# A change to a kernel

A Trainium2 kernel in raw Bass. Each change is traced through the code before it is run; then its result is given, and at the end why.

## The inputs

From the reference program:

~~~python
kernel_name = 'mk_gnn_resnorm_d2_gnn_r32_0ab05b'
~~~

The reference program's inputs, by name, type and shape:

~~~text
x: float32 [50000, 128]
src: int32 [50000]
dst: int32 [50000]
L0_gnn_W: float32 [128, 128]
L0_gnn_Wres: float32 [128, 128]
L0_gnn_gamma: float32 [128]
L0_gnn_beta: float32 [128]
L1_gnn_W_enc: float32 [128, 128]
L1_gnn_b_enc: float32 [128]
L1_gnn_msg_W1: float32 [2, 128, 256]
L1_gnn_msg_b1: float32 [2, 128]
L1_gnn_msg_W2: float32 [2, 128, 128]
L1_gnn_msg_b2: float32 [2, 128]
L1_gnn_upd_W: float32 [2, 128, 256]
L1_gnn_upd_b: float32 [2, 128]
L1_gnn_ln_g: float32 [2, 128]
L1_gnn_ln_b: float32 [2, 128]
L1_gnn_W_out: float32 [128, 128]
L1_gnn_b_out: float32 [128]
~~~

## The kernel

This version passes the check below. Parts that the changes do not touch are left out, as marked.

~~~python
from contextlib import ExitStack
import concourse.bass as bass
from concourse import mybir
F32, F16, I32 = mybir.dt.float32, mybir.dt.float16, mybir.dt.int32
ALU, ACT, AX = mybir.AluOpType, mybir.ActivationFunctionType, mybir.AxisListType
P = 128
N, E, D, L = 50000, 50000, 128, 2
J = 4
CH = P * J
NC = -(-N // CH)
NPAD = NC * CH
LAST = (N - (NC - 1) * CH) // J
COLS = NC * J
TP = 392
EFULL = E // TP
EREST = E - EFULL * TP
ESPLIT = EFULL // 16 * 16
SG = 8
SNG = TP // SG
HI, HP, LO = 25, 32, 16
QT = TP // 4
NCHUNK = TP // J
S = 2 * TP
NB = S // 4
RE = 64
# ... lines 26 to 31 stand in the diff
W = P + J
EW = -(-NCHUNK // 3)
EPS = 1e-5
class Mem:
    def semaphore(self, nc, name):
        self.sems.append(nc.alloc_semaphore(self.tag + name))
        return self.sems[-1]
def chunk(table, c):
    return table[bass.ds(c * CH, CH), :].rearrange("(p j) d -> p (j d)", j=J)
def chunk_rows(table, c):
    if is_last(c):
        return table[c * CH:N, :].rearrange("(p j) d -> p (j d)", j=J)
    return chunk(table, c)
def each_chunk(eng, ring, body):
    turns = (NC - 1) // ring
    for b in range(ring):
        body(b, b, 0)
    with eng.Fori(1, turns) as i:
        for b in range(ring):
            body(i * ring + b, b, i)
    for c in range(turns * ring, NC):
# ... lines 53 to 55 left out
def is_last(c):
    return isinstance(c, int) and c == NC - 1
def parts(c):
    return LAST if is_last(c) else P
def slot_uses(ring, b):
    return len(range(b, NC, ring))
# ... lines 62 to 65 left out
def rank_stage(nc, m, a):
    with ExitStack() as ctx:
        sem = lambda n: m.semaphore(nc, n)
        sb = lambda n, s, d=F32: ctx.enter_context(nc.sbuf_tensor(m.tag + n, s, d))
        pb = lambda n, k: ctx.enter_context(nc.psum_tensor(m.tag + n, [P, k, 512], F32))
# ... lines 71 to 75 left out
        eq, before, above = sb("eq", [P, P]), sb("before", [P, P]), sb("above", [P, P])
        hot_hi, hot_lo = sb("hot_hi", [P, TP, HP], F16), sb("hot_lo", [P, TP, LO], F16)
        counts, total = sb("counts", [P, LO, QT]), sb("total", [P, LO])
        cnt, run, under, over = sb("few", [P, LO]), sb("run", [P, LO]), sb("under", [P, LO]), sb("over", [P, 1])
# ... lines 80 to 89 left out
        ps_big, ps_t, ps_r = pb("ps_big", 4), pb("ps_t", 2), pb("ps_r", 2)
        s_pad, s_edges, s_iota, s_const, s_chain = sem("s_pad"), sem("s_edges"), sem("s_iota"), sem("s_const"), sem("s_chain")
        s_digit, s_cnt, s_total, s_masked, s_wide, s_row, s_base = (sem(n) for n in (
            "s_digit", "s_cnt", "s_total", "s_masked", "s_wide", "s_row", "s_base"))
        s_turn, s_turned, s_eq, s_same, s_rank, s_pick, s_pos = (sem(n) for n in ("s_turn", "s_turned", "s_eq", "s_same", "s_rank", "s_pick", "s_pos"))
        s_w, s_hot, s_counted, s_root = sem("s_w"), sem("s_hot"), sem("s_counted"), sem("s_root")
        with nc.Block() as block:
# ... lines 97 to 108 left out
            def _(pool):
# ... lines 110 to 117 left out
                nc.gpsimd.affine_select(out=m.ident[:], in_=ones[:], compare_op=ALU.is_equal, fill=0.0, base=0,
# ... lines 119 to 122 left out
            def _(dve):
# ... lines 124 to 147 left out
                nc.vector.tensor_copy(m.ident_h[:], m.ident[:])
# ... lines 149 to 156 left out
                link(nc.vector.tensor_scalar(it(2), it(2), J * (NC - 1), None, ALU.add))
# ... lines 158 to 189 left out
                nc.vector.tensor_copy(cnt[:], ps_r[:, 0, 0:LO])
                nc.vector.tensor_copy(under[:], ps_r[:, 0, LO:2 * LO])
                link(nc.vector.tensor_reduce(over[:], ps_r[:, 0, 2 * LO:3 * LO], AX.X, ALU.add))
                nc.vector.tensor_tensor(wide[0:HI, :, :], cnt[0:HI, :].unsqueeze(1).to_broadcast([HI, HI, LO]),
                                        m.ident[0:HI, 0:HI].unsqueeze(2).to_broadcast([HI, HI, LO]), ALU.mult).then_inc(s_wide, 1)
# ... lines 195 to 208 left out
                link(nc.vector.tensor_copy(m.cnt[:], ps_r[:, 1, 0:HI * LO]))
                nc.vector.tensor_tensor_scan(out=m.incl[:], data0=m.cnt[:], data1=m.zero_h[:, 0:1].to_broadcast([P, HI * LO]),
                                             initial=0.0, op0=ALU.add, op1=ALU.add)
                def pick(b):
# ... lines 213 to 215 left out
                    nc.vector.tensor_tensor(picked[:, b % 2, :, :], ps_r[:, b % 2, 0:P].rearrange("p (u l) -> p u l", l=LO),
# ... lines 217 to 242 left out
            def _(act):
# ... lines 244 to 251 left out
                def mask(b):
                    for k in range(2):
# ... lines 254 to 256 left out
                        nc.scalar.activation(same[:, b % 2, 4 * k:4 * k + 4, :].rearrange("p u e -> p (u e)"), ps_big[:, (2 * b + k) % 3, :],
                                             ACT.Relu).then_inc(s_same, 1)
# ... lines 259 to 266 left out
            def _(pe):
# ... lines 268 to 275 left out
                for k, mat in enumerate((eq, above, before)):
                    last = nc.tensor.matmul(ps_r[:, 0, k * LO:k * LO + LO], mat[:], total[:], start=True, stop=True)
                last.then_inc(s_masked, 1)
                pe.wait_ge(s_wide, 1)
                nc.tensor.matmul(ps_r[:, 1, 0:HI * LO], ones[0:HI, :], wide[0:HI, :, :].rearrange("p a b -> p (a b)"),
                                 start=True, stop=True).then_inc(s_row, 1)
                pe.wait_ge(s_base, 1)
                def flip(b):
                    if b >= 2:
                        pe.wait_ge(s_turned, b - 1)
                    for k in range(2):
                        t = b * SG + 4 * k
                        last = nc.tensor.matmul(ps_t[:, b % 2, k * P:(k + 1) * P],
                                                hot_hi[:, t:t + 4, :].rearrange("p u h -> p (u h)"), m.ident_h[:], start=True, stop=True)
                    last.then_inc(s_turn, 1)
# ... lines 291 to 301 left out
                def rank(b):
# ... lines 303 to 305 left out
                    for k in range(2):
                        for u in range(4):
                            t = b * SG + 4 * k + u
                            to = ps_r[:, b % 2, (4 * k + u) * LO:(4 * k + u + 1) * LO]
# ... lines 310 to 317 left out
                                                stop=b == SNG - 1 and u == SG - 1)
                    last.then_inc(s_counted, 1)
                for b in range(SNG + 2):
                    if b < SNG:
                        flip(b)
                    if 1 <= b <= SNG:
                        equal(b - 1)
                    if b >= 2:
                        rank(b - 2)
                    if 1 <= b <= SNG:
                        count(b - 1)
def place_stage(nc, m, x):
    R = 4
    with ExitStack() as ctx:
        sem = lambda n: m.semaphore(nc, n)
        sb = lambda n, s, d=F32: ctx.enter_context(nc.sbuf_tensor(m.tag + n, s, d))
        pb = lambda n: ctx.enter_context(nc.psum_tensor(m.tag + n, [P, 512], F32))
        ints = sb("ints", [P, 7, TP], I32)
# ... lines 336 to 346 stand in the diff
        with nc.Block() as block:
            @block.sync
            def _(sp):
# ... lines 350 to 360 stand in the diff
                    sp.wait_ge(s_h, c + 1)
# ... lines 362 to 374 stand in the diff
                def link(ins):
                    links[0] += 1
                    ins.then_inc(s_chain, 1)
                    dve.wait_ge(s_chain, links[0])
                def scale(c):
                    dve.wait_ge(s_x[c % R], 16 * (c // R + 1))
                    if c >= R:
                        dve.wait_ge(s_out[c % R], 16 * (c // R))
                    k = parts(c)
# ... lines 384 to 404 stand in the diff
                        t = g * SG + u
# ... lines 406 to 413 stand in the diff
                link(nc.vector.tensor_copy(it(1), ps_v2[:, 0:TP]))
                nc.vector.tensor_scalar(it(2), it(0), 5, None, ALU.arith_shift_left)
                link(nc.vector.tensor_scalar(it(4), it(1), 2048, None, ALU.add))
                nc.vector.tensor_scalar(it(5), it(4), 7, None, ALU.arith_shift_right)
                link(nc.vector.tensor_scalar(it(6), it(4), 127, None, ALU.bitwise_and))
                nc.vector.tensor_tensor(m.esrc[:], it(2), it(5), ALU.add)
                nc.vector.tensor_copy(m.elocal[:], it(6))
            @block.gpsimd
            def _(pool):
# ... lines 423 to 433 stand in the diff
                        act.wait_ge(s_put, g - 1)
                    for u in range(SG):
# ... lines 436 to 466 stand in the diff
                        first, end = g == 0 and u == 0, g == SNG - 1 and u == SG - 1
                        nc.tensor.matmul(ps_v1[:, 0:COLS], val1[:, g % 2, u, :], hot_q[:, g % 2, u, :], start=first, stop=end)
                        last = nc.tensor.matmul(ps_v2[:, 0:COLS], val2[:, g % 2, u, :], hot_q[:, g % 2, u, :], start=first, stop=end)
# ... lines 470 to 477 stand in the diff
    column = lambda v: v.rearrange("(d o) -> d o", o=1)
    row = lambda v: v.rearrange("(o d) -> o d", o=1).to_broadcast([P, D])
    loads = [(m.w0[:], a["L0_gnn_W"]), (m.wres[:], a["L0_gnn_Wres"]), (m.nat[:, 8, :], a["L1_gnn_W_out"]),
             (m.wenc[:], a["L1_gnn_W_enc"])]
    for l in range(L):
        loads += [(m.nat[:, 4 * l:4 * l + 2, :], a["L1_gnn_msg_W1"][l].rearrange("o (k i) -> o k i", k=2)),
                  (m.nat[:, 4 * l + 2:4 * l + 4, :], a["L1_gnn_upd_W"][l].rearrange("o (k i) -> o k i", k=2)),
                  (m.w2[:, l, :], a["L1_gnn_msg_W2"][l]), (col(B2 + l), column(a["L1_gnn_msg_b2"][l])),
                  (col(LG + l), column(a["L1_gnn_ln_g"][l])), (col(LB + l), column(a["L1_gnn_ln_b"][l])),
                  (m.rows[:, 2 * l, :], row(a["L1_gnn_msg_b1"][l])), (m.rows[:, 2 * l + 1, :], row(a["L1_gnn_upd_b"][l]))]
    loads += [(col(GAMMA), column(a["L0_gnn_gamma"])), (col(BETA), column(a["L0_gnn_beta"])),
              (col(BENC), column(a["L1_gnn_b_enc"])), (m.rows[:, 4, :], row(a["L1_gnn_b_out"]))]
    return loads
def plan_stage(nc, m):
    K = TP // 4
    with ExitStack() as ctx:
        sem = lambda n: m.semaphore(nc, n)
        sb = lambda n, s, d=F32: ctx.enter_context(nc.sbuf_tensor(m.tag + n, s, d))
        pb = lambda n, k: ctx.enter_context(nc.psum_tensor(m.tag + n, [P, k, 512], F32))
# ... lines 497 to 512 left out
        ps_c = pb("ps_c", 4)
        ps_s = [pb("ps_s0", 2), pb("ps_s1", 2)]
        wt, spread = sb("wt", [P, 9, P]), sb("spread", [P, 5, P])
        flat, mean = sb("flat", [S // 7, 7, P], F16), sb("mean", [P, 6, L])
        s_drel, s_flat, s_flat_t, s_d = sem("s_drel"), sem("s_flat"), sem("s_flat_t"), sem("s_d")
        ps_w = [ps_c[:, 3, :], ps_s[0][:, 0, :], ps_s[0][:, 1, :], ps_s[1][:, 0, :], ps_s[1][:, 1, :]]
        s_spread, s_t, s_c, s_m, s_k, s_row = sem("s_spread"), sem("s_t"), sem("s_c"), sem("s_m"), sem("s_k"), sem("s_row")
        s_iota, s_chain, s_cols, s_x, s_n, s_lo, s_hi, s_at, s_loc, s_full, s_rows = (
            sem(n) for n in ("s_iota", "s_chain", "s_cols", "s_x", "s_n", "s_lo", "s_hi", "s_at", "s_loc", "s_full", "s_rows"))
        halves = lambda t: t.rearrange("p (h s) -> p h s", h=2)
        with nc.Block() as block:
            @block.gpsimd
            def _(pool):
# ... lines 526 to 535 left out
                for e in range(PRE):
                    nc.gpsimd.indirect_dma_start(
                        out=m.ring[:, e * W:e * W + P], out_offset=None, in_=m.table_h[:, :],
# ... lines 539 to 541 left out
            def _(dve):
# ... lines 543 to 548 left out
                def weights():
# ... lines 550 to 553 left out
                    for k in range(9):
                        at = ps_c[:, k // 4, (k % 4) * P:(k % 4 + 1) * P]
                        if k % 4 == 2:
                            last = nc.vector.tensor_tensor(wt[:, k, :], at, m.ident[:], ALU.add)
# ... lines 558 to 608 left out
                dve.sem_inc(s_x, 1)
# ... lines 610 to 617 left out
                nc.vector.memset(m.keep[:, 0:1], 0.0)
                nc.vector.tensor_tensor(m.keep[:, 1:S], n_c[:, 1:S], n_c[:, 0:S - 1], ALU.is_equal)
# ... lines 620 to 644 left out
                table = m.steps[:].rearrange("o (b k) -> o b k", k=2)
# ... lines 646 to 649 left out
                pack(table[:, :, 0], 6, [of(7, 3)] + [of(2, j) for j in range(4)], 7)
                pack(table[:, :, 1], 5, [of(8, 3)] + [of(3, j) for j in range(4)], 7)
                nc.vector.tensor_copy(m.slots[:, 0:NB], table[:, :, 1])
# ... lines 653 to 664 left out
            def _(pe):
                for k in range(9):
                    last = nc.tensor.transpose(ps_c[:, k // 4, (k % 4) * P:(k % 4 + 1) * P], m.nat[:, k, :], m.ident[:])
# ... lines 668 to 681 left out
                for k in range(4):
                    at = slice(k * K, k * K + K)
                    to = slice(k * P, k * P + P)
                    for q, row in enumerate((sen_row[:, 1 + k * K:1 + k * K + K], sen_row[:, at], m.cnt[:, at])):
                        nc.tensor.transpose(ps_c[0:K, q, to], row, m.ident[:])
                    nc.tensor.transpose(ps_s[0][0:K, 0, to], m.incl[:, at], m.ident[:])
                    last = nc.tensor.transpose(ps_s[1][0:K, 0, to], m.elocal[:, at], m.ident[:])
                last.then_inc(s_cols, 1)
                pe.wait_ge(s_x, 1)
# ... lines 691 to 698 left out
                reduce(ps_c, lambda k: cnt_w[:, k, :], ended1).then_inc(s_hi, 1)
                for k in range(4):
                    last = nc.tensor.matmul(ps_c[:, 2, 0:NCHUNK], ones[0:K, :], full[:, k, :], start=k == 0, stop=k == 3)
                last.then_inc(s_full, 1)
                pe.wait_ge(s_at, 1)
                reduce(ps_s[0], lambda k: local_t[:, k, :], at_e).then_inc(s_loc, 1)
                pe.wait_ge(s_drel, 1)
                R = S // 7
                for k in range(7):
                    last = nc.tensor.matmul(ps_s[1][0:R, k // 4, (k % 4) * P:(k % 4 + 1) * P], m.drel[:, k * R:(k + 1) * R], m.ident_h[:],
                                            start=True, stop=True)
                last.then_inc(s_flat, 1)
            @block.scalar
            def _(act):
                R = S // 7
                act.wait_ge(s_flat, 1)
                nc.scalar.copy(flat[:, 0:4, :].rearrange("r k e -> r (k e)"), ps_s[1][0:R, 0, :]).then_inc(s_flat_t, 1)
                nc.scalar.copy(flat[:, 4:7, :].rearrange("r k e -> r (k e)"), ps_s[1][0:R, 1, 0:3 * P]).then_inc(s_flat_t, 1)
# ... lines 717 to 726 stand in the diff
        sb = lambda n, s, d=F32: ctx.enter_context(nc.sbuf_tensor(m.tag + n, s, d))
        pb = lambda n, k, b=2: ctx.enter_context(nc.psum_tensor(m.tag + n, [P, b, k], F32))
        ring, first = m.ring, PRE // 4 if degrees else 0
        q_ring = None if degrees else sb("q_ring", [P, RC * CH])
        acc = sb("acc", [P, 4 * RC * AW])
        onehot = sb("onehot", [P, HR, 4, P])
        if not degrees:
# ... lines 734 to 739 stand in the diff
        s_turned, s_pq, s_msg, s_hot, s_seg, s_gap = (sem(n) for n in ("s_turned", "s_pq", "s_msg", "s_hot", "s_seg", "s_gap"))
        s_d = [sem(f"s_d{r}") for r in range(DR)]
        s_out, s_q, s_go, s_q_first = [sem("s_out0"), sem("s_out1")], [sem("s_q0"), sem("s_q1")], sem("s_go"), sem("s_q_first")
        load = lambda eng, at: nc.values_load_multi_w_load_instructions(
            at, engines=(eng,), min_val=0, max_val=2 ** 31 - 1, skip_runtime_bounds_check_because="the table is made in range")[1]
        turn_back = lambda c: NC - 1 - c
        third = lambda words, k: (words[k // 3 % 8] >> (k % 3 * 10)) & 1023
        with nc.Block() as block:
            @block.sync
            def _(sp):
                if not degrees:
                    for c in range(RC):
                        sp.dma_start(q_ring[:, c * CH:(c + 1) * CH], chunk(table_q, turn_back(c))).then_inc(s_q[0] if c else s_q_first, 16)
                    sp.wait_ge(s_q_first, 16)
                    sp.sem_inc(s_n, 1)
                    sp.wait_ge(s_q[0], 16 * (RC - 1))
                sp.sem_inc(s_n, RC if degrees else RC - 1)
                def landed(c):
                    sp.wait_ge(s_out[c % 2], (32 if degrees else 16) * (c // 2 + 1))
                    if not degrees and c + RC < NCHUNK:
                        sp.wait_ge(s_q[c % 2], 16 * (c // 2 + 1) + (16 * (RC - 1) if c % 2 == 0 else 0))
                    sp.sem_inc(s_n, 1)
                for c in range(NCHUNK):
# ... lines 763 to 766 left out
                    if degrees:
                        sp.dma_start(agg[to * P:(to + 1) * P, :], acc[:, at * J * W:(at + 1) * J * W]).then_inc(s_out[c % 2], 16)
                        sp.dma_start(m.deg[:, 1, to * J:(to + 1) * J], acc[:, at * J * W:(at + 1) * J * W].rearrange("p (j w) -> p j w", w=W)[:, :, D],
                                     allow_slow_non_contiguous=True).then_inc(s_out[c % 2], 16)
                    else:
                        sp.dma_start(agg[to * P:(to + 1) * P, :], acc[:, at * CH:(at + 1) * CH]).then_inc(s_out[c % 2], 16)
                        if c + RC < NCHUNK:
                            sp.dma_start(q_ring[:, at * CH:(at + 1) * CH], chunk(table_q, turn_back(c + RC))).then_inc(s_q[c % 2], 16)
# ... lines 775 to 778 left out
            def _(pool):
                if degrees:
# ... lines 781 to 784 left out
                for g in range(first, NCHUNK):
                    if g >= RE // 4:
# ... lines 787 to 789 left out
                        pool.wait_ge(s_seg if degrees else s_pq, third(ends, k))
                        pool.sem_inc(s_go, 1)
                    for j in range(4):
                        e = 4 * g + j
                        nc.gpsimd.indirect_dma_start(
                            out=ring[:, e % RE * W:e % RE * W + P], out_offset=None, in_=table[:, :],
# ... lines 796 to 801 left out
            def _(dve):
                nc.vector.memset(acc[:], 0.0).then_inc(s_zero, 1)
                dve.wait_ge(s_zero, 1)
                slots = {}
                def hot(i):
                    if i >= HR:
                        dve.wait_ge(s_seg, i - HR + 1)
                    nc.vector.tensor_tensor(onehot[:, i % HR, :, :], m.iota[:, 0:P].unsqueeze(1).to_broadcast([P, 4, P]),
                                            m.drel[:, 4 * i:4 * i + 4].unsqueeze(2).to_broadcast([P, 4, P]), ALU.is_equal).then_inc(s_hot_v, 1)
                def chain(i):
                    if i % 8 == 0:
                        slots[0] = load(mybir.EngineType.DVE, m.slots[0:1, i:i + 8])
                    place = [acc[:, bass.ds(slots[0][i % 8] // (1 << (7 + 5 * j)) % 32 * AW, F)] for j in range(4)]
                    for at in place:
                        nc.vector.lower_ap(at)
                    dve.wait_ge(s_seg, i + 1)
                    for j in range(4):
                        s = 4 * i + j
                        to = place[j]
                        if s >= 1:
# ... lines 822 to 833 stand in the diff
                    dve.wait_ge(s_root, 2)
                    nc.vector.reciprocal(m.norm[:, 1, :], m.norm[:, 1, :])
# ... lines 836 to 850 stand in the diff
                    def load_drel(g):
                        if g >= DR:
                            act.wait_ge(s_turned, 2 * DB * (g - DR + 1))
                        act.dma_start(d_ring[:, g % DR, :], m.table_d[0:1, g * DB * CH:(g + 1) * DB * CH].to_broadcast([P, DB * CH])).then_inc(s_d[g % DR], 16)
                    def turn(i):
                        g = i // DB
                        if i % DB == 0:
                            if g + DR - 1 < NB // DB:
                                load_drel(g + DR - 1)
                            act.wait_ge(s_d[g % DR], 16 * (g // DR + 1))
                        if i >= QR:
                            act.wait_ge(s_pq, i - QR + 1)
                        to = turned[:, i % QR, :]
                        nc.scalar.activation(to, d_ring[:, g % DR, i % DB * CH:(i % DB + 1) * CH], ACT.Abs, bias=m.minus_lane[:]).then_inc(s_turned, 1)
                        act.wait_ge(s_turned, 2 * i + 1)
                        nc.scalar.activation(to, to, ACT.Relu, bias=m.one[:], scale=-1.0).then_inc(s_turned, 1)
                    for g in range(DR - 1):
                        load_drel(g)
                    turn(0)
                    turn(1)
                    for i in range(NB):
                        if i + 2 < NB:
                            turn(i + 2)
                        act.wait_ge(s_pq, i + 1)
                        if i >= QR:
                            act.wait_ge(s_seg, i - QR + 1)
                        nc.scalar.activation(msg[:, i % QR, :], ps_m[:, i % QR, :], ACT.Relu).then_inc(s_msg, 1)
            @block.tensor
            def _(pe):
# ... lines 880 to 893 left out
                def combine(i):
# ... lines 895 to 899 left out
                    for j in range(4):
                        to = ps_m[:, i % QR, j * P:(j + 1) * P]
                        nc.tensor.matmul(to, m.ident[:], rows[j], start=True, stop=False)
                        last = nc.tensor.matmul(to, turned[:, i % QR, j * P:(j + 1) * P], slots[j], start=False, stop=True)
                    last.then_inc(s_pq, 1)
                def segment(i):
                    pe.wait_ge(s_hot_v, i + 1)
                    pe.wait_ge(s_msg, i + 1)
                    if i >= QR:
                        pe.wait_ge(s_chain, 4 * (i - QR + 1))
                    for j in range(4):
                        last = nc.tensor.matmul(ps_a[:, i % QR, j * P:(j + 1) * P], msg[:, i % QR, j * P:(j + 1) * P], onehot[:, i % HR, j, :], start=True, stop=True)
                    last.then_inc(s_seg, 1)
                def sum_rows(i):
                    fetch(i)
                    landed, rows = due(i), addressed([row(i, j) for j in range(4)])
                    if i % SHARE == SHARE - 1:
                        pe.wait_ge(s_hot_v, i // SHARE + 1)
                    else:
                        pe.wait_ge(s_hot, i - i // SHARE + 1)
                    if i >= AR:
                        pe.wait_ge(s_chain, 4 * (i - AR + 1))
                    pe.wait_ge(s_prow, landed[0])
                    pe.wait_ge(s_n, landed[1])
# ... lines 924 to 932 stand in the diff
                    if i >= BEHIND:
# ... lines 934 to 940 stand in the diff
    lags = [lag for _, lag in steps]
    first = -(-(RING + max(lags)) // RING)
    end = (NC - 1 + min(lags)) // RING
    def straight(steps_from, steps_to):
        for s in range(steps_from, steps_to):
            for body, lag in steps:
                c = s - lag
                if 0 <= c < NC:
                    body(c, c % RING, c // RING)
    straight(0, RING * first)
    with eng.Fori(first, end) as i:
        for b in range(RING):
            for body, lag in steps:
                body(i * RING + (b - lag), (b - lag) % RING, i + (b - lag) // RING)
    straight(RING * end, NC + max(lags))
def reused(c, ring):
    return not (isinstance(c, int) and c < ring)
def conv_stage(nc, m):
    with ExitStack() as ctx:
        sem = lambda n: m.semaphore(nc, n)
        sb = lambda n, ring=2: ctx.enter_context(nc.sbuf_tensor(m.tag + n, [P, ring, CH], F32))
        pb = lambda n: ctx.enter_context(nc.psum_tensor(m.tag + n, [P, 2, CH], F32))
        r_in, g_t = (sb(n, RING) for n in ("r_in", "g_t"))
        sum_a = ctx.enter_context(nc.sbuf_tensor(m.tag + "sum_a", [P, RING, J * W], F32))
        agg, agg_t = (sb(n) for n in ("agg", "agg_t"))
        ps_a, ps_g = (pb(n) for n in ("ps_a", "ps_g"))
        s_sa, s_r, s_store = ([sem(f"{n}{b}") for b in range(RING)] for n in ("s_sa", "s_r", "s_store"))
        s_agg, s_flip_a, s_agg_t, s_conv, s_g, s_stat = (sem(n) for n in ("s_agg", "s_flip_a", "s_agg_t", "s_conv", "s_g", "s_stat"))
        rows = lambda t: t.rearrange("p (j d) -> p j d", j=J)
        with nc.Block() as block:
            @block.sync
            def _(sp):
                def load(c, b, turn):
                    if reused(c, RING):
                        sp.wait_ge(s_agg, c - (RING - 1))
                    sp.dma_start(sum_a[:, b, :], m.table_s[bass.ds(c * P, P), :]).then_inc(s_sa[b], 16)
                def load_r(c, b, turn):
                    if reused(c, RING):
                        sp.wait_ge(s_g, c - (RING - 1))
                    sp.dma_start(r_in[:, b, :], m.table_r[bass.ds(c * P, P), :]).then_inc(s_r[b], 16)
# ... lines 981 to 984 left out
                for b in range(RING):
                    sp.wait_ge(s_store[b], 16 * slot_uses(RING, b))
            @block.vector
            def _(dve):
                wide = lambda b: sum_a[:, b, :].rearrange("p (j w) -> p j w", w=W)
                def scale(c, b, turn):
# ... lines 991 to 993 left out
                    nc.vector.tensor_tensor(rows(agg[:, b % 2, :]), wide(b)[:, :, 0:D],
                                            m.norm[:, 1, bass.ds(c * J, J)].unsqueeze(2).to_broadcast([P, J, D]), ALU.mult).then_inc(s_agg, 1)
                def add(c, b, turn):
                    dve.wait_ge(s_conv, c + 1)
                    dve.wait_ge(s_r[b], turn * 16 + 16)
# ... lines 999 to 1013 left out
            def _(act):
                def copy_agg(c, b, turn):
# ... lines 1016 to 1018 left out
                    nc.scalar.copy(agg_t[:, b % 2, :], ps_a[:, b % 2, :]).then_inc(s_agg_t, 1)
                pipelined(act, [(copy_agg, 0)])
            @block.tensor
            def _(pe):
                def flip(c, b, turn):
                    pe.wait_ge(s_agg, c + 1)
                    if reused(c, 2):
                        pe.wait_ge(s_agg_t, c - 1)
                    for j in range(J):
                        last = nc.tensor.transpose(ps_a[:, b % 2, j * P:(j + 1) * P], agg[:, b % 2, j * P:(j + 1) * P], m.ident[:])
                    last.then_inc(s_flip_a, 1)
                def product(c, b, turn):
                    pe.wait_ge(s_agg_t, c + 1)
                    if reused(c, 2):
                        pe.wait_ge(s_g, c - 1)
                    nc.tensor.matmul(ps_g[:, b % 2, :], m.w0[:], agg_t[:, b % 2, :], start=True, stop=True).then_inc(s_conv, 1)
                pipelined(pe, [(flip, 0), (product, 1)])
def node_stage(nc, m, x, out, layer):
    conv, final = layer < 0, layer == L - 1
    nxt = layer + 1
    with ExitStack() as ctx:
        sem = lambda n: m.semaphore(nc, n)
        sems = lambda n: [sem(f"{n}{b}") for b in range(RING)]
        sb = lambda n, ring=RING: ctx.enter_context(nc.sbuf_tensor(m.tag + n, [P, ring, CH], F32))
        small = lambda n, k: ctx.enter_context(nc.sbuf_tensor(m.tag + n, [P, 2, J, k], F32))
        one = lambda n, k: ctx.enter_context(nc.sbuf_tensor(m.tag + n, [P, k], F32))
        pbank = lambda n, k: ctx.enter_context(nc.psum_tensor(m.tag + n, [P, k, CH], F32))
# ... lines 1046 to 1052 left out
        if final:
            in_x, v, res, ps_x = sb("in_x"), sb("v"), sb("res"), pbank("ps_x", 2)
# ... lines 1055 to 1057 left out
        s_a, s_x, s_z = sems("s_a"), sems("s_x"), sems("s_z")
        s_store = {k: sems(f"s_store_{k}") for k in "pqzr"}
        (s_pad, s_coef, s_bias, s_sum, s_y, s_stat, s_aggr, s_std, s_rstd, s_shift, s_norm, s_flip_z, s_z_t, s_proj,
         s_out_p, s_out_q, s_extra_m, s_extra, s_added, s_flip_x, s_v, s_stat2, s_aggr2, s_std2, s_rstd2, s_res, s_go) = (sem(n) for n in (
             "s_pad", "s_coef", "s_bias", "s_sum", "s_y", "s_stat", "s_aggr", "s_std", "s_rstd", "s_shift", "s_norm", "s_flip_z",
             "s_z_t", "s_proj", "s_out_p", "s_out_q", "s_extra_m", "s_extra", "s_added", "s_flip_x", "s_v", "s_stat2", "s_aggr2",
             "s_std2", "s_rstd2", "s_res", "s_go"))
        rows = lambda t: t.rearrange("p (j d) -> p j d", j=J)
        over_j = lambda t: t.unsqueeze(1).to_broadcast([P, J, D])
        with nc.Block() as block:
            @block.sync
            def _(sp):
                if conv:
                    sp.wait_ge(s_pad, 1)
                def load(c, b, turn):
# ... lines 1073 to 1075 left out
                    if conv:
                        if reused(c, RING):
                            sp.wait_ge(s_y, c - (RING - 1))
                        sp.dma_start(in_x[0:parts(c), b, :], chunk_rows(x, c)).then_inc(s_x[b], 16)
                    else:
                        sp.dma_start(in_z[:, b, :], m.table_z[layer][bass.ds(c * P, P), :]).then_inc(s_z[b], 16)
                def load_x1(c, b, turn):
                    if reused(c, RING):
                        sp.wait_ge(s_proj, c - (RING - 1))
                    sp.dma_start(in_x[:, b, :], m.table_z[0][bass.ds(c * P, P), :]).then_inc(s_x[b], 16)
                def store(c, b, turn):
                    if final:
                        sp.wait_ge(s_res, c * J + J)
                        sp.dma_start(chunk_rows(out, c), res[0:parts(c), b, :]).then_inc(s_store["r"][b], 16)
# ... lines 1090 to 1095 left out
                for b in range(RING):
                    for k in ("r",) if final else ("z", "p"):
                        sp.wait_ge(s_store[k][b], 16 * slot_uses(RING, b))
            @block.gpsimd
            def _(pool):
                def add_bias(c, b, turn):
                    pool.wait_ge(s_x[b], turn * 16 + 16)
# ... lines 1103 to 1116 left out
            def _(act):
# ... lines 1118 to 1137 left out
                def norm_v(c, b, turn):
# ... lines 1139 to 1141 left out
                    for j in range(J):
                        nc.scalar.activation(res[:, b, j * D:(j + 1) * D], v[:, b, j * D:(j + 1) * D], ACT.Copy,
                                             scale=rstd2[:, b % 2, j, :]).then_inc(s_res, 1)
                def copy_z(c, b, turn):
# ... lines 1146 to 1150 left out
                    nc.scalar.copy(z_t[:, b, :], ps_t[:, b % 2, :]).then_inc(s_z_t, 1)
                def evacuate_q(c, b, turn):
# ... lines 1153 to 1155 left out
                    nc.scalar.copy(q_out[:, b, :], ps_q[:, b % 2, :]).then_inc(s_out_q, 1)
                def store_q(c, b, turn):
                    act.wait_ge(s_out_q, c + 1)
                    act.dma_start(chunk(m.table_q[nxt], c), q_out[:, b, :]).then_inc(s_store["q"][b], 16)
                root_y = root(mv, rstd, s_aggr, s_std, s_norm)
                if final:
                    root_v = root(mv2, rstd2, s_aggr2, s_std2, s_res)
                    pipelined(act, [(norm_y, 4), (norm_v, 9), (root_y, 2), (root_v, 7), (copy_z, 5)])
                else:
                    pipelined(act, [(root_y, 2), (copy_z, 4), (norm_y, 3), (evacuate_q, 5), (store_q, 6)])
                    for b in range(RING):
                        act.wait_ge(s_store["q"][b], 16 * slot_uses(RING, b))
            @block.tensor
            def _(pe):
                part = lambda t, b, j: t[:, b, j * P:(j + 1) * P]
                if conv:
                    pe.wait_ge(s_coef, 7)
                    nc.tensor.matmul(ps_q[:, 0, 0:D], spread[:], m.ident[:], start=True, stop=True).then_inc(s_bias, 1)
                    pe.wait_ge(s_bias, 2)
                def flip(c, b, turn):
                    pe.wait_ge(s_a[b], turn * 16 + 16)
                    if reused(c, 2):
                        pe.wait_ge(s_y, c - 1)
                    for j in range(J):
                        last = nc.tensor.matmul(part(ps_y, b % 2, j), part(in_a, b, j), diag[:], start=True, stop=True)
                    last.then_inc(s_sum, 1)
# ... lines 1182 to 1191 left out
                def flip_z(c, b, turn):
# ... lines 1193 to 1195 left out
                    for j in range(J):
                        last = nc.tensor.transpose(part(ps_t, b % 2, j), part(z, b, j), m.ident[:])
                    last.then_inc(s_flip_z, 1)
                def project(c, b, turn):
                    pe.wait_ge(s_z_t, c + 1)
                    if final:
                        pe.wait_ge(s_x[b], turn * 16 + 16)
# ... lines 1203 to 1206 left out
                    for j in range(J):
                        if final:
                            nc.tensor.matmul(part(ps_q, b % 2, j), part(in_x, b, j), m.ident[:], start=True, stop=False)
# ... lines 1210 to 1214 left out
                if conv:
                    pipelined(pe, [(flip, 1), (flip_z, 4), (project, 5)])
                elif final:
# ... lines 1218 to 1221 left out
            def _(dve):
                if conv:
# ... lines 1224 to 1236 left out
                    nc.vector.tensor_scalar(diag[:], m.ident[:], coef[:, 3:4], None, ALU.mult)
# ... lines 1238 to 1246 left out
                def make_v(c, b, turn):
                    dve.wait_ge(s_proj, c + 1)
                    if reused(c, RING):
                        dve.wait_ge(s_res, c * J - J * (RING - 1))
# ... lines 1251 to 1282 left out
                elif conv:
# ... lines 1284 to 1286 left out
def build(nc, a, out):
    m = Mem()
    table = lambda n, r, w: nc.dram_tensor(n, [r, w], F32, kind="Internal").ap()
    m.table_h = table("table_h", NPAD, D)
    m.table_g, m.table_r = table("table_g", NC * P, CH), table("table_r", NC * P, CH)
    m.table_p, m.table_q = ([table(f"table_{k}{l}", NPAD, D) for l in range(L)] for k in "pq")
    m.table_z = [table(f"table_z{l}", NC * P, CH) for l in range(L)]
    m.table_d = nc.dram_tensor("table_d", [1, S * P], F16, kind="Internal").ap()
    m.table_s, m.table_t = table("table_s", NC * P, J * W), table("table_t", NC * P, CH)
    with ExitStack() as ctx:
        sb = lambda n, s, d=F32: ctx.enter_context(nc.sbuf_tensor(n, s, d))
        m.steps, m.slots = sb("steps", [1, 2 * NB], I32), sb("slots", [1, NB + 4], I32)
# ... lines 1299 to 1303 left out
        m.minus_drel = sb("minus_drel", [P, S])
        m.keep, m.drel, m.ident_h = sb("keep", [P, S]), sb("drel", [P, S], F16), sb("ident_h", [P, P], F16)
        m.deg, m.norm = sb("deg", [P, 2, COLS]), sb("norm", [P, 2, COLS])
        m.ident, m.upper, m.lane, m.eps = sb("ident", [P, P]), sb("upper", [P, P]), sb("lane", [P, 1]), sb("eps", [P, 1])
        m.minus_lane, m.one = sb("minus_lane", [P, 1]), sb("one", [P, 1])
        m.w0, m.wres, m.wproj, m.wout = sb("w0", [P, D]), sb("wres", [P, D]), sb("wproj", [P, L, 3 * D]), sb("wout", [P, D])
        m.uw, m.ub2 = sb("uw", [P, L, D]), sb("ub2", [P, L, D])
        m.bp, m.bq, m.bu, m.bout, m.bn = sb("bp", [P, L, D]), sb("bq", [P, L, D]), sb("bu", [P, L, D]), sb("bout", [P, D]), sb("bn", [P, 2])
        m.iota, m.zero_h = sb("iota", [P, COLS], F16), sb("zero_h", [P, COLS], F16)
        m.stats = sb("stats", [P, NC - 1 + J, 6])
        m.nat, m.w2, m.wenc = sb("nat", [P, 9, P]), sb("w2", [P, L, P]), sb("wenc", [P, P])
        m.cols, m.rows = sb("cols", [P, 10]), sb("rows", [P, 5, P])
        def stage(name, make, *args):
            m.tag, m.sems = name + "_", []
            make(nc, m, *args)
            nc.clear_and_free_semaphores(m.sems)
            nc.all_engine_barrier()
        stage("rank", rank_stage, a)
# ... lines 1322 to 1328 stand in the diff
            stage(f"edges{l}", edge_stage, m.table_p[l], m.table_q[l], m.table_t, False)
            stage(f"nodes{l}", node_stage, a["x"], out, l)
def kernel(**inputs):
    import numpy as np
    import concourse.bacc as bacc
    from concourse.bass_utils import run_bass_kernel_spmd as run
    nc = bacc.Bacc("TRN2", target_bir_lowering=False, num_devices=1)
    arrays, a = {}, {}
    for name, value in inputs.items():
        value = np.ascontiguousarray(value)
        arrays[f"in_{name}"] = value
        a[name] = nc.dram_tensor(f"in_{name}", value.shape, mybir.dt.from_np(value.dtype), kind="ExternalInput").ap()
    out = nc.dram_tensor("out_0", (N, D), F32, kind="ExternalOutput").ap()
    build(nc, a, out)
    return run(nc, [arrays], core_ids=[0]).results[0]["out_0"]
~~~

## The check

Each version is built for the chip and then run in the instruction-level simulator with its race detector on. The run must end, and the outputs must be finite and agree with the reference within bounds. A version can fail by a data race, a semaphore race, a deadlock, NaN or inf, wrong values, a read of memory that it has not written, or a refusal by the build. The simulator fills memory that was never written with NaN and refuses most reads of bytes that still belong to an earlier tile. The race detector takes semaphore waits and drains, with what follows from them, as order. Queue order serves between TensorE's matmuls and transposes, except in the row-tile case below; on another engine it does not order a compute instruction's write after an earlier compute instruction's read, whatever the distance. It also counts as data races, when nothing orders them, two engines on one PSUM bank and 32-partition quadrant, reads included; two matmuls from different row tiles of one tiling mode into one bank and quadrant; and two Pool instructions in which different Q7 cores both read or both write the same 16 partitions, the cores being counted from each operand's start partition. A wait on an engine's compute instruction covers its earlier compute instructions. Most reads of SBUF or PSUM bytes last written under another tensor's name are refused, padding included.

## Change 1, to the kernel above

~~~diff
--- before.py
+++ after.py
@@ -26,6 +26,7 @@
 RC = 8
 RG = 4
 HR, QR, BEHIND = 3, 3, 2
+XR = 4
 DB, DR = 4, 3
 SHARE = 4
 PRE = 48
@@ -336,11 +337,7 @@
         hot_p, hot_q = sb("hot_p", [P, 2, SG, P], F16), sb("hot_q", [P, 2, SG, COLS], F16)
         val1, val2 = sb("val1", [P, 2, SG, P], F16), sb("val2", [P, 2, SG, P], F16)
         xin, h = sb("xin", [P, R, CH]), sb("h", [P, R, CH])
-        x_t, r_out = sb("x_t", [P, 2, CH]), sb("r_out", [P, R, CH])
         ps_v1, ps_v2 = pb("ps_v1"), pb("ps_v2")
-        ps_x, ps_r = [pb("ps_x0"), pb("ps_x1")], [pb("ps_r0"), pb("ps_r1")]
-        s_flip_x, s_x_t, s_res, s_r = sem("s_flip_x"), sem("s_x_t"), sem("s_res"), sem("s_r")
-        s_kept = [sem(f"s_kept{r}") for r in range(R)]
         s_chain, s_h = sem("s_chain"), sem("s_h")
         s_x, s_out = [sem(f"s_x{r}") for r in range(R)], [sem(f"s_out{r}") for r in range(R)]
         s_hot_p, s_hot_q, s_val, s_put, s_got = sem("s_hot_p"), sem("s_hot_q"), sem("s_val"), sem("s_put"), sem("s_got")
@@ -350,11 +347,7 @@
                 def load(c):
                     if c >= R:
                         sp.wait_ge(s_h, c - R + 1)
-                        sp.wait_ge(s_flip_x, c - R + 1)
                     sp.dma_start(xin[0:parts(c), c % R, :], chunk_rows(x, c)).then_inc(s_x[c % R], 16)
-                def keep(c):
-                    sp.wait_ge(s_r, c + 1)
-                    sp.dma_start(m.table_r[c * P:(c + 1) * P, :], r_out[:, c % R, :]).then_inc(s_kept[c % R], 16)
                 for c in range(R):
                     load(c)
                 for c in range(NC):
@@ -362,13 +355,8 @@
                     sp.dma_start(chunk(m.table_h, c), h[:, c % R, :]).then_inc(s_out[c % R], 16)
                     if c + R - 1 < NC and c >= 1:
                         load(c + R - 1)
-                    if c >= 3:
-                        keep(c - 3)
-                for c in range(NC - 3, NC):
-                    keep(c)
                 for b in range(R):
                     sp.wait_ge(s_out[b], 16 * slot_uses(R, b))
-                    sp.wait_ge(s_kept[b], 16 * slot_uses(R, b))
             @block.vector
             def _(dve):
                 links = [0]
@@ -384,21 +372,12 @@
                     rows = lambda t: t[0:k, c % R, :].rearrange("p (j d) -> p j d", j=J)
                     nc.vector.tensor_tensor(rows(h), rows(xin), m.norm[0:k, 0, c * J:(c + 1) * J].unsqueeze(2).to_broadcast([k, J, D]),
                                             ALU.mult).then_inc(s_h, 1)
-                def copy_x(c):
-                    dve.wait_ge(s_flip_x, c + 1)
-                    if c >= 2:
-                        dve.wait_ge(s_res, c - 1)
-                    nc.vector.tensor_copy(x_t[:, c % 2, :], ps_x[c % 2][:]).then_inc(s_x_t, 1)
                 for g in range(SNG):
-                    if g >= 1:
-                        copy_x(2 * g - 2)
                     if g >= 2:
                         dve.wait_ge(s_val, g - 1)
                     nc.vector.tensor_tensor(hot_p[:, g % 2, :, :], m.iota[:, 0:P].unsqueeze(1).to_broadcast([P, SG, P]),
                                             m.pos_low[:, g * SG:g * SG + SG].unsqueeze(2).to_broadcast([P, SG, P]), ALU.is_equal).then_inc(s_hot_p, 1)
                     scale(2 * g)
-                    if g >= 1:
-                        copy_x(2 * g - 1)
                     if g >= 2:
                         dve.wait_ge(s_put, g - 1)
                     for u in range(SG):
@@ -406,8 +385,6 @@
                         last = nc.vector.tensor_scalar(hot_q[:, g % 2, u, :], m.iota[:], m.pos_high[:, t:t + 1], None, ALU.is_equal)
                     last.then_inc(s_hot_q, 1)
                     scale(2 * g + 1)
-                copy_x(NC - 2)
-                copy_x(NC - 1)
                 dve.wait_ge(s_got, 1)
                 it = lambda k: ints[:, k, :]
                 nc.vector.tensor_copy(it(0), ps_v1[:, 0:TP])
@@ -423,11 +400,6 @@
                 nc.gpsimd.memset(m.ring[:].rearrange("p (r w) -> p r w", w=W)[:, :, D:W], 1.0)
             @block.scalar
             def _(act):
-                def relu(c):
-                    act.wait_ge(s_res, c + 1)
-                    if c >= R:
-                        act.wait_ge(s_kept[c % R], 16 * (c // R))
-                    nc.scalar.activation(r_out[:, c % R, :], ps_r[c % 2][:], ACT.Relu).then_inc(s_r, 1)
                 for g in range(SNG):
                     act.wait_ge(s_hot_p, g + 1)
                     if g >= 2:
@@ -436,31 +408,10 @@
                         t = g * SG + u
                         nc.scalar.activation(val1[:, g % 2, u, :], hot_p[:, g % 2, u, :], ACT.Copy, scale=m.v1[:, t:t + 1])
                         last = nc.scalar.activation(val2[:, g % 2, u, :], hot_p[:, g % 2, u, :], ACT.Copy, scale=m.v2[:, t:t + 1])
-                        if g >= 2 and u % 4 == 1:
-                            relu(2 * g - 4 + u // 4)
                     last.then_inc(s_val, 1)
-                for c in range(NC - 4, NC):
-                    relu(c)
             @block.tensor
             def _(pe):
-                def flip(c):
-                    pe.wait_ge(s_x[c % R], 16 * (c // R + 1))
-                    if c >= 2:
-                        pe.wait_ge(s_x_t, c - 1)
-                    for j in range(J):
-                        last = nc.tensor.transpose(ps_x[c % 2][:, j * P:(j + 1) * P], xin[:, c % R, j * P:(j + 1) * P], m.ident[:])
-                    last.then_inc(s_flip_x, 1)
-                def product(c):
-                    pe.wait_ge(s_x_t, c + 1)
-                    if c >= 2:
-                        pe.wait_ge(s_r, c - 1)
-                    nc.tensor.matmul(ps_r[c % 2][:], m.wres[:], x_t[:, c % 2, :], start=True, stop=True).then_inc(s_res, 1)
                 for g in range(SNG):
-                    flip(2 * g)
-                    flip(2 * g + 1)
-                    if g >= 1:
-                        product(2 * g - 2)
-                        product(2 * g - 1)
                     pe.wait_ge(s_hot_q, g + 1)
                     pe.wait_ge(s_val, g + 1)
                     for u in range(SG):
@@ -470,8 +421,6 @@
                     last.then_inc(s_put, 1)
                 pe.wait_ge(s_put, SNG)
                 pe.sem_inc(s_got, 1)
-                product(NC - 2)
-                product(NC - 1)
 B2, LG, LB, GAMMA, BETA, BENC = 0, 2, 4, 6, 7, 8
 def weight_loads(m, a):
     col = lambda k: m.cols[:, k:k + 1]
@@ -717,10 +666,10 @@
                 act.wait_ge(s_flat_t, 2)
                 act.dma_start(m.table_d.rearrange("o (k r e) -> r (o k) e", k=7, r=R), flat[:]).then_inc(s_d, 16)
                 act.wait_ge(s_d, 16)
-def edge_stage(nc, m, table, table_q, agg, degrees):
+def edge_stage(nc, m, table, table_q, agg, degrees, x=None):
     F = P + 1 if degrees else P
     AW = W if degrees else P
-    AR = 4 if degrees else QR
+    AR = 3 if degrees else QR
     where = (lambda j: (j // 2) * 512 + (j % 2) * W) if degrees else (lambda j: j * P)
     with ExitStack() as ctx:
         sem = lambda n: m.semaphore(nc, n)
@@ -734,6 +683,11 @@
             turned, msg = sb("turned", [P, QR, CH]), sb("msg", [P, QR, CH])
             d_ring = sb("d_ring", [P, DR, DB * CH], F16)
             ps_m = pb("ps_m", 512, QR)
+        else:
+            xin, x_t, r_out = sb("xin", [P, XR, CH]), sb("x_t", [P, 2, CH]), sb("r_out", [P, XR, CH])
+            ps_x, ps_r = pb("ps_x", 512, 1), pb("ps_r", 512, 1)
+            s_flip_x, s_x_t, s_res, s_r = sem("s_flip_x"), sem("s_x_t"), sem("s_res"), sem("s_r")
+            s_x, s_kept = [sem(f"s_x{r}") for r in range(XR)], [sem(f"s_kept{r}") for r in range(XR)]
         ps_a = pb("ps_a", 1024 if degrees else 512, AR)
         s_row = [sem(f"s_row{r}") for r in range(RG)]
         s_prow, s_n, s_chain, s_zero, s_root, s_hot_v = sem("s_prow"), sem("s_n"), sem("s_chain"), sem("s_zero"), sem("s_root"), sem("s_hot_v")
@@ -822,12 +776,19 @@
                             dve.wait_ge(s_chain, s)
                         nc.vector.scalar_tensor_tensor(out=to, in0=to, scalar=m.keep[:, s:s + 1], in1=ps_a[:, i % AR, where(j):where(j) + F],
                                                        op0=ALU.mult, op1=ALU.add).then_inc(s_chain, 1)
+                def relu_x(c):
+                    dve.wait_ge(s_res, c + 1)
+                    if c >= XR:
+                        dve.wait_ge(s_kept[c % XR], 16 * (c // XR))
+                    nc.vector.tensor_scalar(r_out[:, c % XR, :], ps_r[:, 0, :], 0.0, None, ALU.max).then_inc(s_r, 1)
                 lag = 2 if degrees else BEHIND + 1
-                for i in range(NB + lag):
+                for i in range(NB + (lag + 2 if degrees else lag)):
                     if i < NB and (not degrees or i % SHARE == SHARE - 1):
                         hot(i)
-                    if i >= lag:
+                    if lag <= i < NB + lag:
                         chain(i - lag)
+                    if degrees and i >= 5 and i % 2 == 1:
+                        relu_x((i - 5) // 2)
                 if degrees:
                     dve.wait_ge(s_n, RC + NCHUNK)
                     nc.vector.tensor_scalar(m.norm[:, 1, :], m.deg[:, 1, :], 1.0, None, ALU.max).then_inc(s_root, 1)
@@ -836,15 +797,39 @@
             @block.scalar
             def _(act):
                 if degrees:
-                    for i in range(NB):
-                        if i % SHARE == SHARE - 1:
-                            continue
+                    def load_x(c):
+                        if c >= XR:
+                            act.wait_ge(s_flip_x, c - XR + 1)
+                        act.dma_start(xin[0:parts(c), c % XR, :], chunk_rows(x, c)).then_inc(s_x[c % XR], 16)
+                    def copy_x(c):
+                        act.wait_ge(s_flip_x, c + 1)
+                        if c >= 2:
+                            act.wait_ge(s_res, c - 1)
+                        nc.scalar.copy(x_t[:, c % 2, :], ps_x[:, 0, :]).then_inc(s_x_t, 1)
+                    def keep(c):
+                        act.wait_ge(s_r, c + 1)
+                        act.dma_start(m.table_r[c * P:(c + 1) * P, :], r_out[:, c % XR, :]).then_inc(s_kept[c % XR], 16)
+                    def hot_a(i):
                         if i >= HR:
                             act.wait_ge(s_seg, i - HR + 1)
                         for j in range(4):
                             nc.scalar.activation(onehot[:, i % HR, j, :], m.iota[:, 0:P], ACT.Abs, bias=m.minus_drel[:, 4 * i + j:4 * i + j + 1]).then_inc(s_gap, 1)
                         act.wait_ge(s_gap, 4 * (i - i // SHARE) + 4)
                         nc.scalar.activation(onehot[:, i % HR, :, :], onehot[:, i % HR, :, :], ACT.Relu, bias=m.one[:], scale=-1.0).then_inc(s_hot, 1)
+                    for c in range(XR):
+                        load_x(c)
+                    for i in range(2 * NC + 7):
+                        if i < NB and i % SHARE != SHARE - 1:
+                            hot_a(i)
+                        if i % 2 == 1:
+                            if 0 <= (i - 3) // 2 < NC:
+                                copy_x((i - 3) // 2)
+                            if XR <= (i + 3) // 2 < NC:
+                                load_x((i + 3) // 2)
+                        elif i >= 8:
+                            keep((i - 8) // 2)
+                    for b in range(XR):
+                        act.wait_ge(s_kept[b], 16 * slot_uses(XR, b))
                     act.wait_ge(s_root, 1)
                     nc.scalar.activation(m.norm[:, 1, :], m.norm[:, 1, :], ACT.Sqrt).then_inc(s_root, 1)
                 else:
@@ -924,9 +909,26 @@
                     for j in range(4):
                         last = nc.tensor.matmul(ps_a[:, i % AR, where(j):where(j) + F], onehot[:, i % HR, j, :], rows[j], start=True, stop=True)
                     last.then_inc(s_seg, 1)
+                def flip_x(c):
+                    pe.wait_ge(s_x[c % XR], 16 * (c // XR + 1))
+                    if c >= 1:
+                        pe.wait_ge(s_x_t, c)
+                    for j in range(J):
+                        last = nc.tensor.transpose(ps_x[:, 0, j * P:(j + 1) * P], xin[:, c % XR, j * P:(j + 1) * P], m.ident[:])
+                    last.then_inc(s_flip_x, 1)
+                def product_x(c):
+                    pe.wait_ge(s_x_t, c + 1)
+                    if c >= 1:
+                        pe.wait_ge(s_r, c)
+                    nc.tensor.matmul(ps_r[:, 0, :], m.wres[:], x_t[:, c % 2, :], start=True, stop=True).then_inc(s_res, 1)
                 def batch(i):
                     if degrees:
-                        sum_rows(i)
+                        if i < NB:
+                            sum_rows(i)
+                        if i % 2 == 0 and i // 2 < NC:
+                            flip_x(i // 2)
+                        if i % 2 == 1 and i >= 3:
+                            product_x((i - 3) // 2)
                         return
                     if i < NB:
                         fetch(i)
@@ -934,7 +936,7 @@
                         segment(i - BEHIND)
                     if i < NB:
                         combine(i)
-                for i in range(NB + (0 if degrees else BEHIND)):
+                for i in range(NB + 2):
                     batch(i)
 RING = 4
 def pipelined(eng, steps):
@@ -1322,7 +1324,7 @@
         m.ring = sb("ring", [P, RE * W])
         stage("place", place_stage, a["x"])
         stage("plan", plan_stage)
-        stage("edges", edge_stage, m.table_h, None, m.table_s, True)
+        stage("edges", edge_stage, m.table_h, None, m.table_s, True, a["x"])
         stage("conv", conv_stage)
         stage("nodes", node_stage, a["x"], out, -1)
         for l in range(L):
~~~

### Trace

1. Hunks in order.
 - `XR = 4` is added.
 - place_stage loses `x_t`, `r_out`, `ps_x`, `ps_r`, `s_flip_x`, `s_x_t`, `s_res`, `s_r`, `s_kept`, with their bodies on sync, DVE, ACT and PE.
 - edge_stage gains parameter `x`, and `AR` goes 4 to 3 for degrees.
 - With degrees it allocates `xin`, `x_t`, `r_out`, one-bank `ps_x` and `ps_r`, and 12 semaphores.
 - DVE gains `relu_x` and a loop of NB+4 trips.
 - ACT gains `load_x`, `copy_x`, `keep` and a loop of 2·NC+7.
 - PE gains `flip_x`, `product_x` and NB+2 trips.
 - The build call passes `a["x"]`.

2. Constants: NC = 98, NB = 784/4 = 196 = 2·NC, LAST = (50000−49664)/4 = 84, W = 132, F = 129.

3. place_stage. Does a removed wait leave a survivor bare? `load(c)` wrote `xin` after both s_h and s_flip_x; the only reader left is `scale`, which increments s_h, and `s_h >= c-R+1` covers it. `h` is guarded by s_out. `hot_p` is guarded by s_val, `hot_q` by s_put, and the value tiles on ACT by s_put. PE waits on s_hot_q and s_val before each group, and `s_got` follows `pe.wait_ge(s_put, SNG)`. The end of sync still waits for every s_out. No removed semaphore name is printed in the remaining stage code.

4. PSUM in edges. `ps_x` [P,1,512] is 2 KiB, `ps_r` 2 KiB, and `ps_a` [P,3,1024] is 12 KiB: 1+1+6 = 8 banks. The old `ps_a` was 4·2 = 8 banks, so nothing else is held there in the degrees form. `ps_m` belongs to the other branch. Each `ps_a` slot is exactly two banks.

5. SBUF. Degrees form: acc 4·8·132·4 = 16896, onehot 6144, new 8192+4096+8192 = 20480, sum 43520. The other form of the same function holds q_ring 16384, acc 16384, onehot 6144, turned and msg 12288, d_ring 12288, sum 63488, beside the same persistent tensors, `m.ring` included. The new total is the smaller one, so space closes.

6. AR = 3. PE writes `ps_a[:, i % AR]` after `s_chain >= 4*(i-AR+1)`. At i=3 that is 4, so chain(0) is done with slot 0. At i=195 it is 772, chain(192), slot 0. DVE reads `i % AR` after `s_seg >= i+1`. Both sides use AR. The slot matches.

7. Trip counts.
 - PE: flip_x on even i, 0..194, c 0..97 (i=196 gives 98, refused); product_x on odd i, 3..197, c 0..97.
 - ACT: copy_x on odd i, 3..197, c 0..97; load_x on odd i, 5..191, c 4..97, after four preloads; keep on even i, 8..202, c 0..97.
 - DVE: relu_x on odd i, 5..199, c 0..97; chain on 2..197, i.e. 0..195.
 Every producer and consumer runs 98 times.
 - For the edge{l} form DVE runs NB+3 trips with chain 0..195, and PE runs NB+2 = NB+BEHIND. Both are unchanged.

8. Can `xin` be overwritten early? `load_x(c)` waits `s_flip_x >= c-3`, so flip_x(c−4) is complete. For c=4 that is 1. flip_x(c) waits `s_x[c%4] >= 16*(c//4+1)`; the next load of that slot starts only after flip_x(c), so two loads never share the count in flight. This heeds the DMA page's warning on shared semaphores (the Trainium skill, DMA: Bandwidth & Descriptors).

9. Last chunk: c=97 loads 84 partitions of slot 1, and flip_x reads all 128. Is anything unwritten? Partitions 84..127 hold chunk 93 under the same name `edges_xin`, loaded in full. The reads are finite. These columns go to padding lanes of table_r, whose partition is the feature; columns j·128+84.. belong to nodes past N, as the removed code also arranged.

10. `ps_x`: flip_x(c) waits `s_x_t >= c`, so copy_x(c−1) finished reading; copy_x(c) waits `s_flip_x >= c+1`. `ps_r`: product_x(c) waits `s_r >= c`, relu_x(c−1) done; relu_x(c) waits `s_res >= c+1`. PE, ACT and DVE never meet in either bank. All four transposes fill the 512 columns before the read.

11. `x_t[c%2]`: copy_x(c) waits `s_res >= c-1`, product_x(c−2) done; product_x waits `s_x_t >= c+1`. `r_out[c%4]`: relu_x waits `s_kept[c%4] >= 16*(c//4)`, which is exactly keep(c−4); keep(c) waits `s_r >= c+1`. At c=5, slot 1, the count is 16 from keep(1). The next increment needs relu_x(5) itself, so no false meet.

12. Deadlock? The relations are written by trip number.
 - PE at i=2c, flip_x(c), needs copy_x(c−1) at ACT 2c+1. Before it, hot_a(2c+1) needs s_seg >= 2c−1, which PE has passed; keep(c−4) at ACT 2c needs relu_x(c−4) at DVE 2c−3, which needs product_x(c−4) at PE 2c−5. Closed.
 - PE at i=2c+3, product_x(c), needs copy_x(c) at ACT 2c+3 (flip at PE 2c) and relu_x(c−1) at DVE 2c+3; there hot needs seg 2c+1, chain(2c+1) needs seg 2c+2, and the relu needs product_x(c−1) at PE 2c+1 and keep(c−5) at ACT 2c−2. All are earlier PE trips.
 - PE sum_rows(i) needs chain(i−3) at DVE i−1 and hot(i) at DVE i or ACT i; the latest relu_x before either needs the product at PE i−3 or earlier.

13. sum_rows(i) also waits on s_n, fed by sync stores that need chains; the exact wait is in a left-out line. With PE held at trip i, DVE can still finish chain(i−1) at trip i+1: seg i is given, and the relu of trip i needs PE i−2. So DVE is not held back by the new work. Of the other engines' counts, Pool gathers wait only on s_seg counts.

14. Tail. PE ends at 197; DVE 199 does relu_x(97), after product at PE 197; ACT 202 issues keep(97), then waits s_kept 16·25, 16·25, 16·24, 16·24, which equal slot_uses. Then `s_root >= 1` comes from DVE after s_n. No cycle. table_r is complete before the stage barrier, and conv reads it afterwards.

15. s_gap: hot_a(4) waits 4·(4−1)+4 = 16; three earlier calls give 12, plus 4. The interleaved copies and DMAs do not touch s_gap. The in-place Relu keeps its wait.

16. Operands: the DVE max has one PSUM input, and ACT copy reads PSUM into SBUF; the PSUM page allows both. Both DMAs are plain ones issued from ACT, which HWDGE takes. fp32 transposes with `m.ident` and a 128×512 product fit one bank each. Adjacent TensorE work is full-height, so no row tiles.

17. `m.wres` is read later than before. Its load site is left out, but place_stage already read it earlier, and the printed plan lines write `wt`, not `m.wres`. `m.norm[:,1]` is not touched by the new chain.

18. Weighing: no fault was found. The riskiest access is relu_x on single-bank `ps_r` against the next product, closed by `pe.wait_ge(s_r, c)`; the next is the three-engine wait ring, closed by step 12. The forecast is a pass, with slight risk in left-out lines that might depend on AR or m.wres.

Verdict before the run: it passes the check (chance of passing: 90 in 100).

### Result

The version passed the check. It also gave the right result on a Trainium2 chip.

## Why change 1 passed

A near version failed with a data race:

~~~text
RaceCondition: Single-core race (core 0)
WRITE(table_r) without proper synchronization with prior op WRITE(table_r) that updates edges_s_kept1 to 400, but this WRITE only waited on edges_s_kept1 >= 384 since its last clear or decrement (1153 increments before that are not counted). Both are SDMA packets (numbered per (queue, engine) ring, over the whole run, in the order their producers registered them): prior is packets on HWDGE queue of Activation (qActDynamicHW) engines 0,1,2,3,4,5,6,7,8,9,10,11,12,13,14,15 (#196 on engine 0); current is packets on HWDGE queue of Activation (qActDynamicHW) engines 0,1,2,3,4,5,6,7,8,9,10,11,12,13,1 [cut]
[cut]
~~~

From that version to this one:

~~~diff
--- before.py
+++ after.py
@@ -829,5 +829,4 @@
                         elif i >= 8:
                             keep((i - 8) // 2)
-                    keep(NC - 1)
                     for b in range(XR):
                         act.wait_ge(s_kept[b], 16 * slot_uses(XR, b))
~~~

The most fragile point is the tail of the ACT queue. `for i in range(2 * NC + 7)` ends at i = 202, and `keep((i - 8) // 2)` there is already keep(97), so each row block of `table_r` is stored once. Slot 1 serves c = 1, 5, ..., 97: 25 stores, `s_kept1` = 400, which the closing `16 * slot_uses(XR, b)` awaits.

The near version adds `keep(NC - 1)` between the loop and those waits. It stores the same `r_out` slot to the same rows again. keep waits only `s_r >= c + 1`; the strongest kept wait behind it is relu_x(97)'s `16 * (c // XR)` = 384. The message says exactly this: a prior write that takes `edges_s_kept1` to 400, and a write that waited only on >= 384. Both sit on the Activation queue, and the Trainium skill (DMA: Bandwidth & Descriptors) states that two DMAs on one queue are not ordered by it: when the later completes, the earlier is guaranteed to have finished reading but not writing. So where the earlier DMA writes the bytes, as here, the later one needs a wait on the full completion count. The rule comes from that page and the message. Both stores carry the same bytes; that version on a chip is not run.

Elsewhere `s_r` and `s_x_t` guard the single-bank `ps_r` and `ps_x`, and `s_kept` guards `r_out`.

The trace in hindsight. Steps 7 and 14 decided it: keep runs on even i from 8 to 202, c = 0..97 once each, and the final waits are 25, 25, 24, 24 times 16. Recounts of the banks (8), bytes (43520 against 63488), the `ps_a` wait (772) and the trip relations of step 12 all hold. Step 13 rests on left-out lines: "Pool gathers wait only on s_seg counts" goes beyond the printed Pool code, and the count in the printed `pe.wait_ge(s_n, landed[1])` comes from `due(i)`, which is not printed. Step 17 rests on the left-out lines that issue the loads; the printed `weight_loads` only lists `m.wres` among them. The pass settles both doubts for this version.

To carry over. When a software-pipelined loop's bound is stretched to include its own drain trips, compute the last index each body receives, and check that no leftover tail call repeats a DMA store before the first one's full completion count has been awaited.
